# A change to a kernel

A Trainium2 kernel in raw Bass. Each change is traced through the code before it is run; then its result is given, and at the end why.

## The reference

~~~python
import numpy as np
import jax
import jax.numpy as jnp
def _softmax(x, axis=-1):
    return jax.nn.softmax(x, axis=axis)
def _gelu(x):
    return jax.nn.gelu(x, approximate=True)
def _silu(x):
    return jax.nn.silu(x)
def _sigmoid(x):
    return jax.nn.sigmoid(x)
def _layernorm(x, axis=-1, eps=1e-05):
    m = jnp.mean(x, axis=axis, keepdims=True)
    v = jnp.var(x, axis=axis, keepdims=True)
    return (x - m) / jnp.sqrt(v + eps)
def _scatter_add(tgt, idx, src, axis=0):
    return tgt.at[idx].add(src)
def _segment_sum(src, seg, n):
    return jax.ops.segment_sum(src, seg, n)
kernel_name = 'mk_macaron_d1_jaxref_r8_1eaaf5'
def setup_inputs(seed: int=0):
    np.random.seed(seed)
    _w = jnp.asarray
    def _L0_attn_setup():
        import jax, jax.numpy as jnp
        import numpy as np
        key = jax.random.key(seed)
        ks = jax.random.split(key, 5)
        Bsz, T, d = (8, 256, 128)
        x = jax.random.normal(ks[0], (Bsz, T, d), dtype=jnp.float32)
        W_in = jax.random.normal(ks[1], (d, d), dtype=jnp.float32) * (1.0 / np.sqrt(d))
        b_in = jnp.zeros((d,), dtype=jnp.float32)
        log_A = -jnp.ones((d,), dtype=jnp.float32)
        B_vec = jax.random.normal(ks[2], (d,), dtype=jnp.float32) * 0.05
        C = jax.random.normal(ks[3], (d, d), dtype=jnp.float32) * 0.05
        D = jnp.zeros((d,), dtype=jnp.float32)
        return {'x': x, 'W_in': W_in, 'b_in': b_in, 'log_A': log_A, 'B_vec': B_vec, 'C': C, 'D': D}
    _L0_attn_in = _L0_attn_setup()
    def _L0_ffn_setup():
        import jax, jax.numpy as jnp
        import numpy as np
        NUM_EXPERTS = 8
        EXPERT_CAPACITY = 2.0
        key = jax.random.key(seed)
        k1, k2, k3, k4 = jax.random.split(key, 4)
        B, T, C, H, E = (4, 512, 128, 512, NUM_EXPERTS)
        x = jax.random.normal(k1, (B, T, C), jnp.float32)
        gate_w = jax.random.normal(k2, (C, E), jnp.float32) * 0.02
        w1 = jax.random.normal(k3, (E, C, H), jnp.float32) * 0.02
        w2 = jax.random.normal(k4, (E, H, C), jnp.float32) * 0.02
        return {'x': x, 'gate_w': gate_w, 'w1': w1, 'w2': w2}
    _L0_ffn_in = _L0_ffn_setup()
    _d = {'L0_attn_x': _L0_attn_in['x'], 'L0_attn_W_in': _L0_attn_in['W_in'], 'L0_attn_b_in': _L0_attn_in['b_in'], 'L0_attn_log_A': _L0_attn_in['log_A'], 'L0_attn_B_vec': _L0_attn_in['B_vec'], 'L0_attn_C': _L0_attn_in['C'], 'L0_attn_D': _L0_attn_in['D'], 'L0_ffn_gate_w': _L0_ffn_in['gate_w'], 'L0_ffn_w1': _L0_ffn_in['w1'], 'L0_ffn_w2': _L0_ffn_in['w2']}
    _x0 = _d['L0_attn_x']
    _d['L0_attn_x'] = jax.random.normal(jax.random.fold_in(jax.random.key(seed), 1), (16, 256, 128), dtype=_x0.dtype)
    del _x0
    return _d
def reference(L0_attn_x, L0_attn_W_in, L0_attn_b_in, L0_attn_log_A, L0_attn_B_vec, L0_attn_C, L0_attn_D, L0_ffn_gate_w, L0_ffn_w1, L0_ffn_w2):
    def _L0_attn_ref(x, W_in, b_in, log_A, B_vec, C, D):
        import jax, jax.numpy as jnp
        import numpy as np
        u = jnp.einsum('btd,de->bte', x, W_in) + b_in
        A = -jnp.exp(log_A)
        b = u * B_vec
        a = jnp.broadcast_to(A, b.shape)
        def combine(e1, e2):
            a1, b1 = e1
            a2, b2 = e2
            return (a1 * a2, b1 * a2 + b2)
        _, h_seq = jax.lax.associative_scan(combine, (a, b), axis=1)
        y = jnp.einsum('bts,sd->btd', h_seq, C)
        return y + x * D
    def _L0_ffn_ref(x, gate_w, w1, w2):
        import jax, jax.numpy as jnp
        import numpy as np
        NUM_EXPERTS = 8
        EXPERT_CAPACITY = 2.0
        B, T, C = x.shape
        E = gate_w.shape[1]
        cap = int(EXPERT_CAPACITY * T / E)
        scores = jnp.einsum('BTC,CE->BTE', x, gate_w)
        probs = jax.nn.softmax(scores, axis=-1)
        probs_et = jnp.transpose(probs, (0, 2, 1))
        top_p, top_idx = jax.lax.top_k(probs_et, cap)
        xin = jnp.take_along_axis(x[:, None, :, :], top_idx[..., None], axis=2)
        h = jax.nn.gelu(jnp.einsum('BElC,ECH->BElH', xin, w1), approximate=False)
        y = jnp.einsum('BElH,EHC->BElC', h, w2)
        y = y * top_p[..., None]
        b_idx = jnp.arange(B)[:, None, None]
        out = jnp.zeros((B, T, C), x.dtype).at[b_idx, top_idx].add(y)
        return out
    x = L0_attn_x
    x = x + 0.5 * _L0_ffn_ref(_layernorm(x, axis=-1), L0_ffn_gate_w, L0_ffn_w1, L0_ffn_w2)
    x = x + _L0_attn_ref(_layernorm(x, axis=-1), L0_attn_W_in, L0_attn_b_in, L0_attn_log_A, L0_attn_B_vec, L0_attn_C, L0_attn_D)
    x = x + 0.5 * _L0_ffn_ref(_layernorm(x, axis=-1), L0_ffn_gate_w, L0_ffn_w1, L0_ffn_w2)
    return x
_drawn_inputs = setup_inputs
def setup_inputs(seed=0):
    import zlib
    import numpy as np
    out = dict(_drawn_inputs(seed))
    spreads = {'L0_attn_b_in': (0.0, 2.0), 'L0_attn_log_A': (-1.0, 0.6), 'L0_attn_D': (0.0, 0.1)}
    factors = {'L0_ffn_gate_w': 5.288, 'L0_ffn_w1': 4.719, 'L0_ffn_w2': 4.641}
    for name, (base, spread) in spreads.items():
        noise = np.random.default_rng([zlib.crc32(name.encode()), seed]).standard_normal(out[name].shape)
        drawn = base * np.exp(spread * noise) if base else spread * noise
        out[name] = jnp.asarray(drawn.astype(out[name].dtype))
    for name, factor in factors.items():
        out[name] = (out[name] * factor).astype(out[name].dtype)
    return out
~~~

## The kernel

This version passes the check below. Parts that the changes do not touch are left out, as marked.

~~~python
import numpy as np
from contextlib import ExitStack, contextmanager
import concourse.bass as bass
from concourse import mybir
FP32 = mybir.dt.float32
FP16 = mybir.dt.float16
INT32 = mybir.dt.int32
UINT32 = mybir.dt.uint32
ALU = mybir.AluOpType
ACT = mybir.ActivationFunctionType
AX = mybir.AxisListType
RED = bass.bass_isa.ReduceOp
class Chain:
    def __init__(self, eng, sem):
        self.eng, self.sem = eng, sem
        self.base, self.local, self.offset = 0, 0, 0
    def signal(self, instruction):
        instruction.then_inc(self.sem, 1)
        self.local += 1
    def wait(self):
        self.eng.wait_ge(self.sem, self.offset + self.base + self.local)
    def link(self, instruction):
        self.signal(instruction)
        self.wait()
    @contextmanager
    def loop(self, start, end, links):
        self.base, self.local = self.base + self.local, 0
        with self.eng.Fori(start, end) as i:
            self.offset = i * links
            self.base -= start * links
            yield i
            assert self.local == links, (self.local, links)
            self.base += start * links
        self.base, self.local, self.offset = self.base + (end - start) * links, 0, 0
def macaron_kernel(nc, x_d, w_in_d, b_in_d, log_a_d, b_vec_d, c_d, d_d, gate_d, w1_d, w2_d, out_d):
    B, T, C = x_d.shape
    E, _, H = w1_d.shape
    P = 128
    TH = T // P
    CAP = 2 * T // E
    HB = B // 2
    NPH = 4
    NCH = 4
    CB = HB // NCH
    CT = CB * TH
    HT = HB * TH
    PAIRS = E // 2
    HC = H // P
    UNITS = 2 * PAIRS * 2
    SLOTS = HB * CAP
    ROUNDS = CAP // 8
    assert C == P and SLOTS == 512 and 2 * CAP == P and HC == 4 and NCH == PAIRS
    EPS = 1e-5
    LN_SCALE = 2.0 ** 10
    GATE_TOP = 2.0 ** 13
    W_TOP = 2.0 ** 15
    H_SCALE = 2.0 ** -4
    Y_SCALE = 2.0 ** -15
    H_CREDIT = 4
    O_CREDIT = 4
    EXP_BITS = 0x7F800000
# ... lines 62 to 64 left out
    with ctx:
        def sb(name, shape, dt=FP32):
            return ctx.enter_context(nc.sbuf_tensor(name, shape, dt))
        def sem(name):
            return ctx.enter_context(nc.semaphore(name))
        x = sb("x", [P, B * TH, C])
        w1f = sb("w1f", [P, E, H])
        w2f = sb("w2f", [P, E, HC, C])
# ... lines 73 to 85 left out
        decay = sb("decay", [P, T])
        ident = sb("ident", [P, P])
        ident16 = sb("ident16", [P, P], FP16)
        iota = sb("iota", [P, T], FP16)
        half_neg = sb("half_neg", [P, HT])
        amax = sb("amax", [P, 4])
        amax_all = sb("amax_all", [P, 4])
        pow2 = sb("pow2", [P, 4])
        scale = sb("scale", [P, 4])
        gelu_scale = sb("gelu_scale", [P, 1])
        h_scale = sb("h_scale", [P, 1])
        exp_scale = sb("exp_scale", [P, 1])
        out_scale = sb("out_scale", [P, 1])
        stats = sb("stats", [P, NCH, CT, 6])
        mv = sb("mv", [P, NCH, CT, 2])
        var_eps = sb("var_eps", [P, NCH, CT])
        rstd = sb("rstd", [P, NCH, CT])
        stats_a = sb("stats_a", [P, HT, 6])
        mv_a = sb("mv_a", [P, HT, 2])
        var_eps_a = sb("var_eps_a", [P, HT])
        rstd_a = sb("rstd_a", [P, HT])
        carrier = sb("carrier", [P, 1])
        act_spare = sb("act_spare", [P, 1])
        zf = sb("zf", [P, CT, C])
        xn = sb("xn", [P, 2, HT, C], FP16)
        xt = sb("xt", [P, 2, CT, 2, P], FP16)
        za = sb("za", [P, CT, C])
        zd = sb("zd", [P, CT, C])
        zt = sb("zt", [P, CT * P])
        bt = sb("bt", [P, CT * P])
        hseq = sb("hseq", [P, CT * P])
        smax = sb("smax", [P, HT])
        sdiff = sb("sdiff", [P, HT, E])
        sexp = sb("sexp", [P, HT, E])
        ssum = sb("ssum", [P, HT])
        srec = sb("srec", [P, HT])
        xo = sb("xo", [P, O_CREDIT, TH, C])
        probs = sb("probs", [P, HT, E])
        RW = HB * E
        ranked = sb("ranked", [RW, T])
        top = sb("top", [RW, CAP])
        idx = sb("idx", [RW, CAP], UINT32)
        top2 = sb("top2", [RW, 2, CAP])
        idx2 = sb("idx2", [RW, 2, CAP])
        idx_s = sb("idx_s", [P, PAIRS, HB])
        top_s = sb("top_s", [P, PAIRS, HB])
        onehot = sb("onehot", [P, HB, PAIRS, T], FP16)
        onehot_t = sb("onehot_t", [P, 2, TH, PAIRS * P], FP16)
        xin = sb("xin", [P, 2, E, HB, CAP], FP16)
        hs = sb("hs", [P, 4, 2, 2 * SLOTS], FP16)
        yt = sb("yt", [P, HB, 2, CAP])
        yf = sb("yf", [P, 2, 4, C])
        ys = sb("ys", [P, 2, HB, PAIRS, C], FP16)
        ps = ctx.enter_context(nc.psum_tensor("ps", [P, 8, 512], FP32))
        Y_BANK, TY_BANK, SIDE_BANK, SCORE_BANK = 4, 5, 6, 7
        FINAL_BANKS = [0, 1, 2, 3, SIDE_BANK, SCORE_BANK, 0, 1]
        side = ps[:, SIDE_BANK, :]
        xt_banks = [ps[:, bank, :].bitcast(FP16).rearrange("p (t s c) -> p t s c", t=CT, s=2) for bank in (TY_BANK, Y_BANK)]
        gram = ps[:, 0, 0:C]
        score = ps[:, SCORE_BANK, 0:HT * E].rearrange("p (h b e) -> p h b e", h=TH, e=E)
        x_in = [sem(f"x_in{k}") for k in range(NCH + 1)]
        gate_in, w1_in, w2_in, att_in = sem("gate_in"), sem("w1_in"), sem("w2_in"), sem("att_in")
        consts = sem("consts")
        gate_max, gate_shared, gate_scaled = sem("gate_max"), sem("gate_shared"), sem("gate_scaled")
        w1_squares, w2_gram, w2_squares = sem("w1_squares"), sem("w2_gram"), sem("w2_squares")
        w_shared, w_scaled = sem("w_shared"), sem("w_scaled")
        w_high, w1_split, w2_split = sem("w_high"), sem("w1_split"), sem("w2_split")
        gate_high, gate_split = sem("gate_high"), sem("gate_split")
        loga_exp = sem("loga_exp")
        dve_chain, act_chain, pool_chain = sem("dve_chain"), sem("act_chain"), sem("pool_chain")
        ln_var, ln_rstd, xn_high = sem("ln_var"), sem("ln_rstd"), sem("xn_high")
        xn_ready, xn_last = sem("xn_ready"), sem("xn_last")
        xt_ready, xt_copied, scored = sem("xt_ready"), sem("xt_copied"), sem("scored")
        sdiff_ready, sexp_ready, probs_ready = sem("sdiff_ready"), sem("sexp_ready"), sem("probs_ready")
        pt_turned, topk_ready, topk_turned = sem("pt_turned"), sem("topk_ready"), sem("topk_turned")
        onehot_ready, turned, turned_copied = sem("onehot_ready"), sem("turned"), sem("turned_copied")
        gathered, high_copied, low_copied = sem("gathered"), sem("high_copied"), sem("low_copied")
# ... lines 163 to 171 left out
        CREDIT = 2
        def tiles_of(half, i):
            return bass.ds(half * HT + i * CT, CT) if not isinstance(i, int) else slice(half * HT + i * CT, half * HT + (i + 1) * CT)
        def at(i, n):
            return bass.ds(i, n) if not isinstance(i, int) else slice(i, i + n)
        def att_part(part):
            return slice(0, CT) if part == 0 else slice(CT, HT)
        block = ctx.enter_context(nc.Block())
        @block.sync
        def _(sp):
# ... lines 182 to 191 left out
            sp.dma_start(c_mat[:, :], c_d).then_inc(att_in, 16)
            sp.dma_start(d_row[:, :], d_d.rearrange("(a c) -> a c", a=1).broadcast_to([P, C])).then_inc(att_in, 16)
            for dst, src in ((b_in, b_in_d), (b_vec, b_vec_d), (log_a, log_a_d)):
                sp.dma_start(dst[:, :], src.rearrange("(c a) -> c a", a=1)).then_inc(att_in, 16)
            for k in range(2):
                sp.wait_ge(x_updated, O_CREDIT + 2 * HB + (k + 1) * HB // 2)
# ... lines 198 to 204 left out
        def _(pool):
            chain = Chain(pool, pool_chain)
            chain.link(nc.gpsimd.memset(ident[:, :], 0.0))
            chain.link(nc.gpsimd.affine_select(out=ident[:, :], in_=ident[:, :], compare_op=ALU.not_equal,
                                               fill=1.0, base=0, pattern=[[-1, P]], channel_multiplier=1))
            nc.gpsimd.tensor_copy(ident16[:, :], ident[:, :]).then_inc(consts, 1)
            nc.gpsimd.memset(half_neg[:, :], -0.5).then_inc(consts, 1)
            nc.gpsimd.iota(iota[:, :], pattern=[[1, T]], base=0, channel_multiplier=0,
                           allow_small_or_imprecise_dtypes=True).then_inc(consts, 1)
            pool.wait_ge(consts, 3)
            def ffn_rstd(c, k=0):
                pool.wait_ge(ln_var, c + 1)
                nc.gpsimd.tensor_tensor(rstd[:, k, :], var_eps[:, k, :], half_neg[:, 0:CT], ALU.pow).then_inc(ln_rstd, 1)
            def att_rstd_pool(p, part):
                pool.wait_ge(att_var, (p - 1) * 2 + part + 1)
                t = att_part(part)
                nc.gpsimd.tensor_tensor(rstd_a[:, t], var_eps_a[:, t], half_neg[:, t], ALU.pow).then_inc(att_rstd, 1)
            def att_skip(a, half, i):
                pool.wait_ge(z_ready, a + 1)
                if not (isinstance(a, int) and a == 0):
                    pool.wait_ge(xd_added, a)
                tiles = tiles_of(half, i)
                chain.link(nc.gpsimd.tensor_tensor(zd[:, :, :], za[:, :, :],
                                                   d_row[:, :].unsqueeze(1).broadcast_to([P, CT, C]), ALU.mult))
                nc.gpsimd.tensor_tensor(x[:, tiles, :], x[:, tiles, :], zd[:, :, :], ALU.add).then_inc(xd_added, 1)
            def xn_part(c, i, z=zf):
                pool.wait_ge(xn_high, c + 1)
                hi, lo = (xn[:, part, at(i * CT, CT), :] for part in range(2))
                nc.gpsimd.tensor_tensor(lo, z[:, :, :], hi, ALU.subtract).then_inc(xn_ready, 1)
            def y_low(p, i):
                for g in range(2):
                    pool.wait_ge(y_high, (p * PAIRS + i) * 2 + g + 1)
                    hi, lo = (ys[:, part, 4 * g:4 * g + 4, at(i, 1), :] for part in range(2))
                    nc.gpsimd.tensor_tensor(lo, yf[:, g, :, :].unsqueeze(2), hi, ALU.subtract).then_inc(y_split, 1)
            def x_update(p, b, k):
                pool.wait_ge(o_copied, O_CREDIT + p * HB + b + 1)
                xs = x[:, at((p % 2) * HT + b * TH, TH), :]
                nc.gpsimd.tensor_tensor(xs, xs, xo[:, k, :, :], ALU.add).then_inc(x_updated, 1)
            pool.nop().then_inc(y_split, CREDIT)
            pool.nop().then_inc(x_updated, O_CREDIT)
            pool.wait_ge(gate_max, 1)
            nc.gpsimd.partition_all_reduce(amax_all[:, 2:3], amax[:, 2:3], P, RED.max).then_inc(gate_shared, 1)
            for i in range(NCH):
                ffn_rstd(i, i)
# ... lines 249 to 251 left out
            for k, squares in enumerate((w1_squares, w2_squares)):
                pool.wait_ge(squares, 1)
                nc.gpsimd.partition_all_reduce(amax_all[:, k:k + 1], amax[:, k:k + 1], P, RED.add).then_inc(w_shared, 1)
            pool.wait_ge(w_high, 1)
            nc.gpsimd.tensor_tensor(w1s[:, 1, :, :], w1f[:, :, :], w1s[:, 0, :, :], ALU.subtract).then_inc(w1_split, 1)
            pool.wait_ge(w_high, 2)
            nc.gpsimd.tensor_tensor(w2s[:, 1, :, :, :], w2f[:, :, :, :], w2s[:, 0, :, :, :], ALU.subtract).then_inc(w2_split, 1)
            for p in range(NPH):
                half, nxt = p - 1, (p + 1) * NCH
# ... lines 261 to 280 left out
        def _(act):
            chain = Chain(act, act_chain)
            def tables(function):
                nc.scalar.activation(act_spare[:, :], half_neg[:, 0:1], function)
            def xt_copy(c, k=0):
                act.wait_ge(xt_ready, c + 1)
                nc.scalar.copy(xt[:, k, :, :, :], xt_banks[k]).then_inc(xt_copied, 1)
            def zt_copy(a):
                act.wait_ge(zt_ready, a + 1)
                nc.scalar.copy(zt[:, :], side).then_inc(zt_copied, 1)
            def bt_make(a):
                act.wait_ge(u_ready, a + 1)
                if not (isinstance(a, int) and a == 0):
                    act.wait_ge(hseq_ready, a)
                nc.scalar.activation(bt[:, :], side, ACT.Identity, bias=b_times_b[:, :],
                                     scale=b_vec[:, :]).then_inc(bt_ready, 1)
            def softmax_exp(ph):
                act.wait_ge(sdiff_ready, ph + 1)
                nc.scalar.activation(sexp[:, :, :], sdiff[:, :, :], ACT.Exp, scale=exp_scale[:, :]).then_inc(sexp_ready, 1)
            def turned_copy(p, b, k):
                act.wait_ge(turned, p * HB + b + 1)
                if not (p == 0 and isinstance(b, int) and b < 2):
                    act.wait_ge(gathered, p * HB + b - 1)
                nc.scalar.copy(onehot_t[:, k, :, :].rearrange("p h s -> p (h s)"),
                               ps[:, Y_BANK + k, :].bitcast(FP16)).then_inc(turned_copied, 1)
            def high_copy(p, b, k):
                act.wait_ge(gathered, p * HB + b + 1)
                nc.scalar.copy(xin[:, 0, :, at(b, 1), :],
                               ps[:, 2 * k, :].rearrange("p (e o s) -> p e o s", e=E, o=1)).then_inc(high_copied, 1)
            def gelu(p, i, u):
                n = p * UNITS + i * 4 + u
                act.wait_ge(up_done, n + 1)
                act.wait_ge(h_low, n + 1)
                nc.scalar.activation(hf[:, u, :], ps[:, 2 * (u % 2):2 * (u % 2) + 2, :].rearrange("p a b -> p (a b)"),
                                     ACT.Gelu, scale=gelu_scale[:, :]).then_inc(gelu_done, 1)
            def high(p, i, u):
                n = p * UNITS + i * 4 + u
                if u in act_high[p]:
                    act.wait_ge(gelu_done, CREDIT + n + 1)
                    nc.scalar.activation(hs[:, u, 0, :], hf[:, u, :], ACT.Copy, scale=h_scale[:, :]).then_inc(h_high, 1)
            def y_high_copy(p, i):
                for g in range(2):
                    act.wait_ge(y_weighed, CREDIT + (p * PAIRS + i) * 2 + g + 1)
                    nc.scalar.copy(ys[:, 0, 4 * g:4 * g + 4, at(i, 1), :], yf[:, g, :, :].unsqueeze(2)).then_inc(y_high, 1)
            def y_copy(p, i, k):
                act.wait_ge(down_done, p * E + i * 2 + k + 1)
                nc.scalar.copy(yt[:, :, k, :], ps[:, Y_BANK, :].rearrange("p (b s) -> p b s", b=HB)).then_inc(y_copied, 1)
            def o_copy(p, b, k):
                act.wait_ge(scattered, p * HB + b + 1)
                act.wait_ge(x_updated, p * HB + b + 1)
                nc.scalar.activation(xo[:, k, :, :], ps[:, k, 0:TH * C].rearrange("p (h c) -> p h c", h=TH), ACT.Copy,
                                     scale=out_scale[:, :]).then_inc(o_copied, 1)
# ... lines 333 to 407 left out
        def _(dve):
            chain = Chain(dve, dve_chain)
            link = chain.link
            def carry():
                nc.vector.tensor_scalar(carrier[:, :], half_neg[:, 0:1], 1.0, None, ALU.mult)
            def statistics(tile, st):
                for t in range(st.shape[1]):
                    last = nc.vector.bn_stats(st[:, t, :], x[:, tile + t, :])
                link(last)
            def variance(st, m, ve, ready, scale=1.0):
                for t in range(st.shape[1]):
                    last = nc.vector.bn_aggr(m[:, t, :], st[:, t, :])
                link(last)
                nc.vector.tensor_scalar(ve, m[:, :, 1], EPS, scale, ALU.add, ALU.mult).then_inc(ready, 1)
            def normalise(half, i, m, r, z, first=0):
                for t in range(CT):
                    last = nc.vector.tensor_scalar(z[:, t, :], x[:, half * HT + i * CT + t, :], m[:, at(first + t, 1), 0],
                                                   r[:, at(first + t, 1)], ALU.subtract, ALU.mult)
                return last
            def ffn_stats(half, i, k=0):
                statistics(half * HT + i * CT, stats[:, k])
            def ffn_var(k=0):
                variance(stats[:, k], mv[:, k], var_eps[:, k, :], ln_var, LN_SCALE ** -2)
            def ffn_norm(c, half, i, k=0, z=zf, p=0):
                dve.wait_ge(ln_rstd, c + 1)
                if not isinstance(c, int):
                    dve.wait_ge(xn_ready, NCH + p * (NCH - 1) + i)
                elif c >= NCH:
                    dve.wait_ge(xn_ready, NCH + (p + 1) * (NCH - 1))
                elif c >= 2:
                    dve.wait_ge(xn_ready, c - 1)
                link(normalise(half, i, mv[:, k], rstd[:, k, :], z))
                nc.vector.tensor_copy(xn[:, 0, at(i * CT, CT), :], z[:, :, :]).then_inc(xn_high, 1)
            def xn_low(p, i):
                dve.wait_ge(xn_high, (p + 2) * NCH)
                hi, lo = (xn[:, part, i * CT:(i + 1) * CT, :] for part in range(2))
                nc.vector.tensor_tensor(lo, zf[:, :, :], hi, ALU.subtract).then_inc(xn_last, 1)
                dve.wait_ge(xn_last, p + 1)
            def att_stats(half, part):
                t = att_part(part)
                statistics(half * HT + t.start, stats_a[:, t])
                variance(stats_a[:, t], mv_a[:, t], var_eps_a[:, t], att_var)
            def att_norm(a, half, i):
                if isinstance(i, int):
                    dve.wait_ge(att_rstd, half * 2 + 1)
                else:
                    dve.wait_ge(att_rstd, half * 2 + 2)
                if not (isinstance(a, int) and a == 0):
                    dve.wait_ge(xd_added, a)
                    dve.wait_ge(zt_ready, a)
                normalise(half, i, mv_a, rstd_a, za, i * CT).then_inc(z_ready, 1)
            def scan_constants():
                dve.wait_ge(loga_exp, 1)
                link(nc.vector.memset(decay[:, :], -1.0))
                nc.vector.tensor_scalar(b_times_b[:, :], b_in[:, :], b_vec[:, :], None, ALU.mult)
                link(nc.vector.tensor_scalar(decay[:, :], decay[:, :], exp_a[:, :], None, ALU.mult))
            def att_scan(a):
                dve.wait_ge(bt_ready, a + 1)
                for b in range(CB):
                    rows = slice(b * T, (b + 1) * T)
                    last = nc.vector.tensor_tensor_scan(hseq[:, rows], decay[:, :], bt[:, rows], 0.0, ALU.mult, ALU.add)
                last.then_inc(hseq_ready, 1)
            def att_add(a, half, i):
                dve.wait_ge(v_ready, a + 1)
                dve.wait_ge(xd_added, a + 1)
                xs = x[:, tiles_of(half, i), :]
                nc.vector.tensor_tensor(xs, side.rearrange("p (t c) -> p t c", t=CT), xs, ALU.add).then_inc(v_added, 1)
            def softmax_diff(ph):
                dve.wait_ge(scored, (ph + 1) * NCH)
                sc = score.rearrange("p h b e -> p (h b) e")
                link(nc.vector.tensor_reduce(smax[:, :], sc, AX.X, ALU.max))
                nc.vector.tensor_tensor(sdiff[:, :, :], sc, smax[:, :].unsqueeze(2).broadcast_to([P, HT, E]),
                                        ALU.subtract).then_inc(sdiff_ready, 1)
            def softmax_probs(ph):
                dve.wait_ge(sexp_ready, ph + 1)
                link(nc.vector.tensor_reduce(ssum[:, :], sexp[:, :, :], AX.X, ALU.add))
                link(nc.vector.reciprocal(srec[:, :], ssum[:, :]))
                nc.vector.tensor_tensor(probs[:, :, :], sexp[:, :, :], srec[:, :].unsqueeze(2).broadcast_to([P, HT, E]),
                                        ALU.mult).then_inc(probs_ready, 1)
            def topk(ph, meanwhile={}):
                dve.wait_ge(pt_turned, ph + 1)
                link(nc.vector.tensor_copy(ranked[:, :], side[0:RW, 0:T]))
                def keep(r):
                    cols = slice(8 * r, 8 * r + 8)
                    nc.vector.tensor_copy(idx2[:, :, cols], idx[:, cols].unsqueeze(1).broadcast_to([RW, 2, 8]))
                    return nc.vector.tensor_scalar(top2[:, :, cols], top[:, cols].unsqueeze(1).broadcast_to([RW, 2, 8]),
                                                   Y_SCALE, None, ALU.mult)
                for r in range(ROUNDS):
                    best = top[:, 8 * r:8 * r + 8]
                    chain.signal(nc.vector.max(best, ranked[:, :]))
                    if r > 0:
                        keep(r - 1)
                    chain.wait()
                    found = nc.vector.max_index(idx[:, 8 * r:8 * r + 8], best, ranked[:, :])
                    if r in meanwhile:
                        meanwhile[r]()
                    if r < ROUNDS - 1:
                        found = nc.vector.match_replace(ranked[:, :], best, ranked[:, :], -1.0)
                    link(found)
                keep(ROUNDS - 1).then_inc(topk_ready, 1)
                dve.wait_ge(topk_turned, ph + 1)
                for dst, at0 in ((idx_s, 0), (top_s, RW)):
                    src = side[:, at0:at0 + RW].rearrange("p (b q o) -> p o q b", q=PAIRS, o=2)
                    for par in range(2):
                        rows = slice(par * CAP, (par + 1) * CAP)
                        last = nc.vector.tensor_copy(dst[rows, :, :], src[rows, par, :, :])
                link(last)
            def build(p, b):
                for q in range(PAIRS):
                    last = nc.vector.tensor_scalar(onehot[:, at(b, 1), q, :], iota[:, :].unsqueeze(1),
                                                   idx_s[:, q, at(b, 1)], None, ALU.is_equal)
                last.then_inc(onehot_ready, 1)
            def low_copy(p, b, k):
                dve.wait_ge(gathered, p * HB + b + 1)
                nc.vector.tensor_scalar(xin[:, 1, :, at(b, 1), :],
                                        ps[:, 2 * k + 1, :].rearrange("p (e o s) -> p e o s", e=E, o=1),
                                        1.0, None, ALU.mult).then_inc(low_copied, 1)
            def h_parts(p, i, u):
                n = p * UNITS + i * 4 + u
                if u not in act_high[p]:
                    dve.wait_ge(gelu_done, CREDIT + n + 1)
                    link(nc.vector.tensor_scalar(hs[:, u, 0, :], hf[:, u, :], h_scale[:, :], None, ALU.mult))
                else:
                    dve.wait_ge(h_high, highs[p] + i * len(act_high[p]) + act_high[p].index(u) + 1)
                nc.vector.scalar_tensor_tensor(hs[:, u, 1, :], hf[:, u, :], h_scale[:, :], hs[:, u, 0, :],
                                               ALU.mult, ALU.subtract).then_inc(h_low, 1)
            def y_weigh(p, i, g, bank=TY_BANK):
                n = (p * PAIRS + i) * 2 + g
                dve.wait_ge(y_turned, n + 1)
                dve.wait_ge(y_split, n + 1)
                nc.vector.tensor_tensor(yf[:, g, :, :], ps[:, bank, :].rearrange("p (b c) -> p b c", b=4),
                                        top_s[:, at(i, 1), 4 * g:4 * g + 4].rearrange("p o b -> p (o b)").unsqueeze(2).broadcast_to([P, 4, C]),
                                        ALU.mult).then_inc(y_weighed, 1)
            def y_low_final(p, g):
                dve.wait_ge(y_high, (p * PAIRS + PAIRS - 1) * 2 + g + 1)
                hi, lo = (ys[:, part, 4 * g:4 * g + 4, PAIRS - 1, :] for part in range(2))
                nc.vector.tensor_tensor(lo, yf[:, g, :, :], hi, ALU.subtract).then_inc(y_final, 1)
            def x_update_final(p, b):
                dve.wait_ge(scattered, p * HB + b + 1)
                xs = x[:, (p % 2) * HT + b * TH:(p % 2) * HT + (b + 1) * TH, :]
                nc.vector.scalar_tensor_tensor(xs, ps[:, FINAL_BANKS[b], 0:TH * C].rearrange("p (h c) -> p h c", h=TH),
                                               out_scale[:, :], xs, ALU.mult, ALU.add).then_inc(x_final, 1)
            dve.nop().then_inc(low_copied, CREDIT)
            dve.nop().then_inc(h_low, H_CREDIT)
            dve.nop().then_inc(y_weighed, CREDIT)
            def pow2_scale(cols):
                link(nc.vector.tensor_scalar(pow2[:, cols].bitcast(INT32), amax_all[:, cols].bitcast(INT32),
                                             EXP_BITS, None, ALU.bitwise_and))
                link(nc.vector.tensor_scalar(pow2[:, cols], pow2[:, cols], 2.0 ** -60, None, ALU.max))
                link(nc.vector.reciprocal(scale[:, cols], pow2[:, cols]))
                link(nc.vector.tensor_scalar(scale[:, cols], scale[:, cols], GATE_TOP, None, ALU.mult))
            dve.wait_ge(gate_in, 16)
            nc.vector.tensor_reduce(amax[:, 2:3], gwf[:, :], AX.X, ALU.max, apply_absolute_value=True).then_inc(gate_max, 1)
            dve.wait_ge(gate_shared, 1)
            pow2_scale(slice(2, 3))
            nc.vector.tensor_scalar(exp_scale[:, :], pow2[:, 2:3], 1.0 / (GATE_TOP * LN_SCALE), None, ALU.mult).then_inc(gate_scaled, 1)
            def weight_scale(k):
                dve.wait_ge(w_shared, k + 1)
                w, pw, sc = amax_all[:, k:k + 1], pow2[:, k:k + 1], scale[:, k:k + 1]
                link(nc.vector.tensor_scalar(w, w, 2.0 ** -100, 2.0 ** 100, ALU.max, ALU.min))
                link(nc.vector.tensor_scalar(pw.bitcast(INT32), w.bitcast(INT32), 1, EXP_BITS,
                                             ALU.logical_shift_right, ALU.bitwise_and))
                link(nc.vector.tensor_scalar(pw, pw, 2.0 ** 64, None, ALU.mult))
                link(nc.vector.reciprocal(sc, pw))
                link(nc.vector.tensor_scalar(sc, sc, W_TOP, None, ALU.mult))
                if k == 0:
                    nc.vector.tensor_scalar(h_scale[:, :], sc, H_SCALE, None, ALU.mult)
                    nc.vector.tensor_scalar(gelu_scale[:, :], pw, 1.0 / (W_TOP * LN_SCALE), None, ALU.mult).then_inc(w_scaled, 1)
                else:
                    link(nc.vector.tensor_scalar(out_scale[:, :], pow2[:, 0:1], pw, None, ALU.mult))
                    nc.vector.tensor_scalar(out_scale[:, :], out_scale[:, :], 0.5 / (W_TOP * W_TOP * H_SCALE * Y_SCALE),
                                            None, ALU.mult).then_inc(w_scaled, 1)
            def w2_square_sum():
                dve.wait_ge(w2_gram, 1)
                link(nc.vector.tensor_tensor(hseq[:, 0:C], gram, ident[:, :], ALU.mult))
                nc.vector.tensor_reduce(amax[:, 1:2], hseq[:, 0:C], AX.X, ALU.add).then_inc(w2_squares, 1)
            def first_norm(i):
                ffn_norm(i, 0, i, i, za if i % 2 else zf)
            for i in range(NCH):
                dve.wait_ge(x_in[i], 16)
                ffn_stats(0, i, i)
                ffn_var(i)
                if i == 1:
                    dve.wait_ge(gate_high, 1)
                    nc.vector.scalar_tensor_tensor(gws[:, 1, :], gwf[:, :], scale[:, 2:3], gws[:, 0, :],
                                                   ALU.mult, ALU.subtract).then_inc(gate_split, 1)
                if i >= 1:
                    first_norm(i - 1)
# ... lines 596 to 601 left out
            for p in range(NPH):
# ... lines 603 to 636 left out
                h_parts(p, 0, 2)
                with chain.loop(0, PAIRS - 1, (4 - len(act_high[p])) + 3 * with_ffn) as i:
                    if with_att:
                        att_norm(att + i + 1, half, i + 1)
# ... lines 641 to 664 left out
                if with_ffn:
                    softmax_probs(p + 1)
                    topk(p + 1, {0: lambda: y_weigh(p, PAIRS - 1, 0), 1: lambda: y_weigh(p, PAIRS - 1, 1, Y_BANK)})
                else:
                    y_weigh(p, PAIRS - 1, 0)
                    y_weigh(p, PAIRS - 1, 1, Y_BANK)
# ... lines 671 to 674 left out
                if with_ffn:
                    dve.wait_ge(x_updated, O_CREDIT + (p + 1) * HB)
        @block.tensor
        def _(pe):
            def att_turn(a):
                pe.wait_ge(z_ready, a + 1)
                for t in range(CT):
                    last = nc.tensor.transpose(side[:, t * P:(t + 1) * P], za[:, t, :], ident[:, :])
                last.then_inc(zt_ready, 1)
            def att_in_proj(a):
                pe.wait_ge(zt_copied, a + 1)
                nc.tensor.matmul(side, w_in[:, :], zt[:, :], start=True, stop=True).then_inc(u_ready, 1)
            def att_out_proj(a):
                pe.wait_ge(hseq_ready, a + 1)
                for t in range(CT):
                    last = nc.tensor.matmul(side[:, t * P:(t + 1) * P], hseq[:, t * P:(t + 1) * P], c_mat[:, :],
                                            start=True, stop=True)
                last.then_inc(v_ready, 1)
            def xn_turn(c, i, k=0, p=0):
                if isinstance(i, int) and c >= NCH:
                    pe.wait_ge(xn_last, c // NCH)
                elif isinstance(i, int):
                    pe.wait_ge(xn_ready, c + 1)
                else:
                    pe.wait_ge(xn_ready, NCH + p * (NCH - 1) + i + 1)
                if not (isinstance(c, int) and c < NCH):
                    pe.wait_ge(y_weighed, CREDIT + 2 * (c - NCH))
                for t in range(CT):
                    for part in range(2):
                        last = nc.tensor.transpose(xt_banks[k][:, t, part, :], xn[:, part, i * CT + t, :], ident16[:, :])
                last.then_inc(xt_ready, 1)
            def scores(c, i, buf=0):
                pe.wait_ge(xt_copied, c + 1)
                for t in range(CT):
                    dst = score[:, t % TH, i * CB + t // TH, :]
                    for k, (a, b) in enumerate(((0, 0), (0, 1), (1, 0))):
                        last = nc.tensor.matmul(dst, xt[:, buf, t, a, :], gws[:, b, :], start=(k == 0), stop=(k == 2))
                last.then_inc(scored, 1)
            def turn_probs(ph):
                pe.wait_ge(probs_ready, ph + 1)
                for h in range(TH):
                    last = nc.tensor.transpose(side[0:RW, h * P:(h + 1) * P],
                                               probs[:, h * HB:(h + 1) * HB, :].rearrange("p b e -> p (b e)"), ident[:, :])
                last.then_inc(pt_turned, 1)
            def turn_topk(ph):
                pe.wait_ge(topk_ready, ph + 1)
                for k, m in enumerate((idx2, top2)):
                    last = nc.tensor.transpose(side[:, k * RW:(k + 1) * RW], m[:, :, :].rearrange("r a s -> r (a s)"),
                                               ident[0:RW, 0:RW])
                last.then_inc(topk_turned, 1)
            def turn_onehot(p, b, k):
                pe.wait_ge(onehot_ready, p * HB + b + 1)
                dst = ps[:, Y_BANK + k, :].bitcast(FP16).rearrange("p (h q s) -> p h q s", h=TH, q=PAIRS)
                for h in range(TH):
                    for q in range(PAIRS):
                        last = nc.tensor.transpose(dst[:, h, q, :], onehot[:, b, q, h * P:(h + 1) * P], ident16[:, :])
                last.then_inc(turned, 1)
            def gather(p, b, k):
                pe.wait_ge(turned_copied, p * HB + b + 1)
                pe.wait_ge(high_copied, p * HB + b + 1)
                pe.wait_ge(low_copied, p * HB + b + 1)
                for part in range(2):
                    for h in range(TH):
                        last = nc.tensor.matmul(ps[:, 2 * k + part, :], xn[:, part, b * TH + h, :], onehot_t[:, k, h, :],
                                                start=(h == 0), stop=(h == TH - 1))
                last.then_inc(gathered, 1)
            def up(p, i, u):
                n = p * UNITS + i * 4 + u
                pe.wait_ge(gelu_done, n + 1)
                e = i * 2 + u // 2
                for j in range(2):
                    cols = slice((2 * (u % 2) + j) * P, (2 * (u % 2) + j + 1) * P)
                    for k, (a, b) in enumerate(((0, 0), (0, 1), (1, 0))):
                        last = nc.tensor.matmul(ps[:, 2 * (u % 2) + j, :], w1s[:, a, e, cols],
                                                xin[:, b, e, :, :].rearrange("p b s -> p (b s)"),
                                                start=(k == 0), stop=(k == 2))
                last.then_inc(up_done, 1)
            def down(p, i, u):
                n = p * UNITS + i * 4 + u
                e = i * 2 + u // 2
                pe.wait_ge(h_low, H_CREDIT + n + 1)
                if u % 2 == 0:
                    pe.wait_ge(y_copied, p * E + e + 1)
                for j in range(2):
                    for k, (a, b) in enumerate(((0, 0), (1, 0), (0, 1))):
                        last = nc.tensor.matmul(ps[:, Y_BANK, :], w2s[:, a, e, 2 * (u % 2) + j, :],
                                                hs[:, u, b, j * SLOTS:(j + 1) * SLOTS],
                                                start=(u % 2 == 0 and j == 0 and k == 0), stop=(u % 2 == 1 and j == 1 and k == 2))
                if u % 2 == 1:
                    last.then_inc(down_done, 1)
            def turn_y(p, i, g, bank=TY_BANK):
                n = (p * PAIRS + i) * 2 + g
                pe.wait_ge(y_copied, 1 + p * E + i * 2 + 2)
                if bank != Y_BANK:
                    pe.wait_ge(y_weighed, n + 1)
                for b in range(4):
                    last = nc.tensor.transpose(ps[:, bank, b * P:(b + 1) * P], yt[:, 4 * g + b, :, :].rearrange("p a s -> p (a s)"), ident[:, :])
                last.then_inc(y_turned, 1)
            def scatter(p, b, k, pairs):
                if 0 in pairs and p < NPH - 1:
                    pe.wait_ge(o_copied, p * HB + b + 1)
                for h in range(TH):
                    for q in pairs:
                        for part in range(2):
                            last = nc.tensor.matmul(ps[:, k, h * C:(h + 1) * C], onehot[:, b, q, h * P:(h + 1) * P],
                                                    ys[:, part, b, q, :], start=(h == 0 and q == 0 and part == 0),
                                                    stop=(h == TH - 1 and q == PAIRS - 1 and part == 1))
                if PAIRS - 1 in pairs:
                    last.then_inc(scattered, 1)
# ... lines 784 to 792 left out
            for e in range(E):
                if e == 1:
                    turn_probs(0)
                for k in range(HC):
                    last = nc.tensor.matmul(gram, w2f[:, e, k, :], w2f[:, e, k, :], start=(e == 0 and k == 0),
                                            stop=(e == E - 1 and k == HC - 1))
            last.then_inc(w2_gram, 1)
# ... lines 800 to 887 left out
_INS = ['L0_attn_x', 'L0_attn_W_in', 'L0_attn_b_in', 'L0_attn_log_A', 'L0_attn_B_vec', 'L0_attn_C', 'L0_attn_D',
        'L0_ffn_gate_w', 'L0_ffn_w1', 'L0_ffn_w2']
def kernel(**inputs):
# ... lines 891 to 896 left out
    for name in _INS:
        a = _np.ascontiguousarray(inputs[name])
        arrays[f"in_{name}_dram"] = a
        args.append(nc.dram_tensor(f"in_{name}_dram", a.shape, _mybir.dt.from_np(a.dtype), kind="ExternalInput").ap())
    shape = inputs['L0_attn_x'].shape
    out = nc.dram_tensor("out_dram", shape, _mybir.dt.float32, kind="ExternalOutput").ap()
# ... lines 903 to 906 left out
~~~

## The check

Each version is built for the chip and then run in the instruction-level simulator with its race detector on. The run must end, and the outputs must be finite and agree with the reference within bounds. A version can fail by a data race, a semaphore race, a deadlock, NaN or inf, wrong values, a read of memory that it has not written, or a refusal by the build. The simulator fills memory that was never written with NaN and refuses most reads of bytes that still belong to an earlier tile. The race detector takes semaphore waits and drains, with what follows from them, as order. Queue order serves between TensorE's matmuls and transposes, except in the row-tile case below; on another engine it does not order a compute instruction's write after an earlier compute instruction's read, whatever the distance. It also counts as data races, when nothing orders them, two engines on one PSUM bank and 32-partition quadrant, reads included; two matmuls from different row tiles of one tiling mode into one bank and quadrant; and two Pool instructions in which different Q7 cores both read or both write the same 16 partitions, the cores being counted from each operand's start partition. A wait on an engine's compute instruction covers its earlier compute instructions. Most reads of SBUF or PSUM bytes last written under another tensor's name are refused, padding included.

## Change 1, to the kernel above

~~~diff
--- before.py
+++ after.py
@@ -490,7 +490,7 @@
                 def keep(r):
                     cols = slice(8 * r, 8 * r + 8)
                     nc.vector.tensor_copy(idx2[:, :, cols], idx[:, cols].unsqueeze(1).broadcast_to([RW, 2, 8]))
-                    return nc.vector.tensor_scalar(top2[:, :, cols], top[:, cols].unsqueeze(1).broadcast_to([RW, 2, 8]),
+                    return nc.vector.tensor_scalar(top2[:, :, cols][:, :, ::-1], top[:, cols].unsqueeze(1).broadcast_to([RW, 2, 8]),
                                                    Y_SCALE, None, ALU.mult)
                 for r in range(ROUNDS):
                     best = top[:, 8 * r:8 * r + 8]
~~~

### Trace

1. The diff has one hunk, inside `keep(r)` of `topk`. The output operand of the `tensor_scalar` goes from `top2[:, :, cols]` to `top2[:, :, cols][:, :, ::-1]`. It touches SBUF tensor `top2`, shape [RW, 2, CAP], and no semaphore, bank or wait.

2. Sizes. B=16, T=256, E=8, so HB=8, CAP=2*256/8=64, RW=HB*E=64, ROUNDS=8. SLOTS=8*64=512 agrees with the assert. `cols = slice(8*r, 8*r+8)`: r=0 gives 0..7, r=3 gives 24..31, r=7 gives 56..63.

3. What the new operand addresses. `top2[:, :, cols]` is [64, 2, 8] with steps row, 64, 1. Reversed on the last axis, it starts at element 8r+7 with step -1 and count 8. For r=0 and copy 0 the elements are 7,6,...,0; for copy 1 they are 71,...,64. For r=7: 63..56 and 127..120. The set of bytes is the same as before, within the tensor, so every element of `top2` is still written before `turn_topk` reads it.

4. Is a negative step legal? The Trainium skill's Vector engine page gives the 2x_1P condition as step ±1, so the engine takes negative steps; the operands are fp32 in SBUF, 4-byte aligned. Partition step is untouched. Whether the slicing of a tensor's access pattern takes `::-1` in the builder is not shown; NumPy-like indexing is described, with no statement about negative steps. A refusal stays possible but has no printed support.

5. Does an overlap of input and output arise? The input is `top`, the output `top2`, different tensors, so the order in which elements are visited does not matter to the values.

6. What the values become. `nc.vector.max(best, ranked)` gives the eight largest of the round in `top[:, 8r..8r+7]`, and `max_index` gives their positions in `idx[:, 8r..8r+7]`, slot for slot. `keep` copies `idx[:, 8r+j]` to `idx2[:, :, 8r+j]`, unreversed, while `top[:, 8r+j]*Y_SCALE` now lands in `top2[:, :, 8r+7-j]`. Slot 0 thus pairs the index of the largest with the probability of the eighth; slot 3 pairs rank 4 with rank 5; slot 7 the eighth with the largest.

7. Does something downstream undo the reversal? `turn_topk` transposes both: `for k, m in enumerate((idx2, top2))`, each through `m[:, :, :].rearrange("r a s -> r (a s)")`, with the same identity. Both land in `side` with slot on the partition, and the copies `dst[rows, :, :] = src[rows, par, :, :]` use the same `rows` for `idx_s` and `top_s`. No reversal there. `build` compares iota with `idx_s[:, q, b]`, so slot s of the gather holds token idx[s]; `y_weigh` multiplies slot s by `top_s` at s. The weight is that of another token. The scatter goes by the same `onehot`, so the wrongly weighted y lands on token idx[s].

8. Is the slot order free? A permutation applied to both index and probability would be, since the scatter is a sum. Here it is applied to one only.

9. How large is the error? Within a group of eight among 64 of 256 tokens, the probabilities are sorted. In the first group the largest and eighth of 256 differ clearly: gate weights are 0.02*5.288≈0.106 per element over 128 unit-variance inputs, so scores have a spread of about 0.106*sqrt(128)≈1.2. Softmax over 8 experts then spreads widely: the top of 256 may be about 0.8 and the eighth about 0.55, tens of percent off in the weight. Later groups, such as ranks 57..64, differ by several percent. w1 and w2 are enlarged too (about 0.094 and 0.093), giving h entries near unit size and y near unit size, so 0.5*y*p errors for top tokens are of order 0.1 against x of order 1. Both FFN passes and all experts are hit. The bounds of the check are not shown, but the fp16 high/low splitting suggests they are tight, and this error is far above rounding.

10. Order and races. `keep(r-1)` still writes columns 8(r-1).. on the Vector engine, disjoint per round; `keep(ROUNDS - 1).then_inc(topk_ready, 1)` still signals, and `pe.wait_ge(topk_ready, ph + 1)` precedes the read. Rewrites in the next phase cover the same bytes as before, after `dve.wait_ge(topk_turned, ph + 1)`. `link` counts are unchanged. All values stay finite.

11. Weighing: the certain fault is the mispairing of probabilities and token indices within each group of eight, met on every schedule. A builder refusal of `::-1` is a lesser possibility; races, hangs and unwritten reads are not opened. The forecast is finite, wrong values.

Verdict before the run: it gives wrong values (chance of passing: 4 in 100).

### Result

The version gave wrong values.

~~~text
output 0 (16, 256, 128): relative error 9.533e-02 (under 2e-2 is asked for); farthest at (1, 99, 82): 1.3007614612579346 for 3.2156076431274414
~~~

## Trying a fix

Step 6 found this mispairing. Relative error 9.533e-02 against the 2e-2 asked for, with 1.3007614612579346 for 3.2156076431274414 farthest at (1, 99, 82), fits weights of other tokens. The repair must store `idx2` in the order of `top2`; reversing its output too keeps the changed line.

~~~diff
--- before.py
+++ after.py
@@ -490,5 +490,5 @@
                 def keep(r):
                     cols = slice(8 * r, 8 * r + 8)
-                    nc.vector.tensor_copy(idx2[:, :, cols], idx[:, cols].unsqueeze(1).broadcast_to([RW, 2, 8]))
+                    nc.vector.tensor_copy(idx2[:, :, cols][:, :, ::-1], idx[:, cols].unsqueeze(1).broadcast_to([RW, 2, 8]))
                     return nc.vector.tensor_scalar(top2[:, :, cols][:, :, ::-1], top[:, cols].unsqueeze(1).broadcast_to([RW, 2, 8]),
                                                    Y_SCALE, None, ALU.mult)
~~~

Rank j of round r now puts its index and its probability into slot 8r+7-j, so `build` and `y_weigh` again refer to one token, and the scatter sums over slots in another order. The bytes written, the signals and the waits stay as they were. The new risk is the negative step on a `tensor_copy` that converts UINT32 to FP32; the same slicing was already built and run on `top2`, so the risk is small. Chance of passing: 95 in 100.

The patched version passed the check.

The pass confirms that reversing `idx2` as well restores the pairing; the patched version was not run on a chip. The patch cures the fault, adds no wait and keeps the reversed `top2`. It gives up only the order of falling probability over the slots of each group of eight, which no printed reader of `idx_s` or `top_s` needs. The run printed no error figure, so how close the values came is not shown.

## Why change 1 failed

Gather, weight and scatter are tied only by slot number: `build` reads `idx_s` and `y_weigh` reads `top_s` at the same slot. Any order of slots is right if both tensors share it. Before the change, the plain `cols` on both outputs of `keep` ensured that.

The fault is arithmetic that follows from the code, so a chip would give wrong values too (not run).

The trace in hindsight. The forecast was right, by the real cause. Step 6 decided it; steps 7 and 8 closed the escape that a later line reverses the order back or that slot order is free for one tensor alone. The pass of the patched version bears out step 8: the same permutation on both is harmless. Step 9's probabilities, 0.8 and 0.55, and its remark that the bounds are tight are guesses; the message gives the bound as 2e-2, and its relative error of 9.533e-02 is far above that. The doubt of step 4, whether the builder takes a negative step, is settled for both outputs: each version was built and ran to the end. No race or hang was reported, as step 10 expected.

To carry over. When a change reorders one of two buffers that are paired slot by slot, such as a top-k's values and indices, follow both to their last use and check that the same permutation is applied to each.
